# Cross-attention followed by a top-two mixture-of-experts feed-forward layer

A Trainium2 kernel in raw Bass, and a series of changes to it. Each change is traced through the code, then its result is given.

The kernel handles 2048 tokens as 16 tiles of 128, in four groups of four tiles. A head runs the attention of the first group tile by tile through a staggered pipeline of stages, and each later group's attention is interleaved with the expert loop of the group before it. The tensor engine does transposes and products into eight named PSUM banks, the scalar engine evacuates part of the results and applies the exponential and the ReLU, the vector engine does statistics, masking, gating and accumulation, and Pool builds constants and takes part of the elementwise work. Every order between engines comes from explicit semaphores with counted waits. Dependences inside the vector engine go through the `Chain` helper, which counts its marks on `dve_chain` and waits for the running total, or through other semaphores that the engine raises and waits on itself.

## The inputs

The reference program's inputs, by name, type and shape:

~~~text
x: float32 [32, 64, 128]
ctx_1024: float32 [32, 64, 128]
L0_xattn_Wq: float32 [128, 128]
L0_ffn_gate_W: float32 [128, 8]
L0_ffn_W1: float32 [8, 128, 256]
L0_ffn_b1: float32 [8, 256]
L0_ffn_W2: float32 [8, 256, 128]
L0_ffn_b2: float32 [8, 128]
~~~

## The kernel

This version passes the check below.

~~~python
import concourse.bass as bass
from concourse import mybir
from contextlib import ExitStack
fp32 = mybir.dt.float32
fp16 = mybir.dt.float16
i32 = mybir.dt.int32
ALU = mybir.AluOpType
ACT = mybir.ActivationFunctionType
AX = mybir.AxisListType
class Chain:
    def __init__(self, engine, semaphore, base=0):
        self.engine, self.semaphore, self.base, self.count = engine, semaphore, base, 0
    def mark(self, instruction):
        instruction.then_inc(self.semaphore, 1)
        self.count += 1
    def wait(self):
        self.engine.wait_ge(self.semaphore, self.base + self.count)
    def link(self, instruction, meanwhile=None):
        self.mark(instruction)
        if meanwhile:
            meanwhile()
        self.wait()
def xattn_moe(nc, x, ctx, wq, gate_w, w1, b1, w2, b2, out):
    P = 128
    BATCH, SEQ, D = x.shape
    E, _, HID = w1.shape
    TOKENS = BATCH * SEQ
    TILES = TOKENS // P
    TG = 4
    GROUPS = TILES // TG
    GT = TG * P
    C = HID // P
    EPS = 1e-5
    SCALE = float(D) ** -0.5
    MASKED = 1e30
    SX, SW, SH = 16.0, 64.0, 16.0
    FULL = (0, 3, 6)
    FULL_LAST = (0, 7)
    HB = 2 * C
    Y_FREE = 2
    PAIRS = E // 2
    NB2 = 3 * 32
    x_v = x.rearrange("b s d -> (b s) d").rearrange("(t p) d -> p t d", p=P)
    ctx_v = ctx.rearrange("b s d -> (b s) d").rearrange("(t p) d -> p t d", p=P)
    out_v = out.rearrange("b s d -> (b s) d").rearrange("(t p) d -> p t d", p=P)
    w1_v = w1.rearrange("e d h -> d e h")
    w2_v = w2.rearrange("e (c p) n -> p (e c) n", p=P)
    def is_split(g, e):
        return e not in (FULL_LAST if isinstance(g, int) and g == GROUPS - 1 else FULL)
    def splits(g, e):
        return g * (E - len(FULL)) + sum(is_split(g, i) for i in range(e + 1))
    stack = ExitStack()
    with stack:
        def sb(name, shape, dt=fp32):
            return stack.enter_context(nc.sbuf_tensor(name, shape, dt))
        def bank(name):
            return stack.enter_context(nc.psum_tensor(name, [P, 512], fp32))
        def sem(name):
            return stack.enter_context(nc.semaphore(name))
        x_sb = sb("x_sb", [P, TILES, D])
        ctx_sb = sb("ctx_sb", [P, TG, D])
        wq_sb = sb("wq_sb", [P, D])
        gate_sb = sb("gate_sb", [P, E])
        b1_rows = sb("b1_rows", [E * C, P])
        b2_rows = sb("b2_rows", [NB2, D])
        w1_sb = sb("w1_sb", [P, E, HID])
        w2_sb = sb("w2_sb", [P, E, C, D])
        ident = sb("ident", [P, P])
        ident16 = sb("ident16", [P, P], fp16)
        mask = sb("mask", [P, P])
        restart = sb("restart", [P, TG, E])
        half = sb("half", [P, TILES])
        gram = sb("gram", [P, D])
        wqT = sb("wqT", [P, D])
        b1T = sb("b1T", [P, 2, E * C])
        w1_hi = sb("w1_hi", [P, E, HID], fp16)
        w1_lo = sb("w1_lo", [P, E, HID], fp16)
        w2_hi = sb("w2_hi", [P, E, C, D], fp16)
        w2_lo = sb("w2_lo", [P, E, C, D], fp16)
        gate_hi = sb("gate_hi", [P, E], fp16)
        gate_lo = sb("gate_lo", [P, E], fp16)
        b2_cat = sb("b2_cat", [NB2, D], fp16)
        stats = sb("stats", [P, TILES, 6])
        mv = sb("mv", [P, TILES, 2])
        rstd = sb("rstd", [P, TILES])
        xn = sb("xn", [P, TG, D])
        xnT = sb("xnT", [P, TG, P])
        ctxT = sb("ctxT", [P, TG, P])
        gT = sb("gT", [P, TG, P])
        neg_s = sb("neg_s", [P, TG, P])
        neg_max = sb("neg_max", [P, TG])
        probs = sb("probs", [P, TG, P])
        row_sum = sb("row_sum", [P, TG])
        inv_sum = sb("inv_sum", [P, TG])
        probsT = sb("probsT", [P, TG, P])
        uT = sb("uT", [P, TG, P])
        x1 = sb("x1", [P, TG, D])
        stats2 = sb("stats2", [P, TG, 6])
        mv2 = sb("mv2", [P, TG, 2])
        var2 = sb("var2", [P, TG])
        rstd2 = sb("rstd2", [P, TG])
        xf = sb("xf", [P, TG, D])
        logits = sb("logits", [P, TG, E])
        top8 = sb("top8", [P, TG, 8])
        below = sb("below", [P, TG, E])
        gate_exp = sb("gate_exp", [P, TG, E])
        is_second = sb("is_second", [P, TG, E])
        nth = sb("nth", [P, TG, E])
        one_above = sb("one_above", [P, TG])
        above = sb("above", [P, TG, E])
        chosen = sb("chosen", [P, TG, E])
        sum_two = sb("sum_two", [P, TG])
        sum_all = sb("sum_all", [P, TG])
        inv_two = sb("inv_two", [P, TG])
        weight = sb("weight", [P, TG, E])
        weight_y = sb("weight_y", [P, TG, E])
        weight_cat = sb("weight_cat", [P, TG, NB2], fp16)
        weight_catT = sb("weight_catT", [NB2, TG, P], fp16)
        x_hi = sb("x_hi", [P, GROUPS, GT], fp16)
        x_lo = sb("x_lo", [P, GROUPS, GT], fp16)
        h = sb("h", [P, HB, GT])
        h_hi = sb("h_hi", [P, HB, GT], fp16)
        h_lo = sb("h_lo", [P, HB, GT], fp16)
        acc = sb("acc", [P, TILES, D])
        psA, psB, psC, psD = (bank(f"ps{c}") for c in "ABCD")
        psH = [bank(f"psH{i}") for i in range(2)]
        psY = [bank(f"psY{i}") for i in range(2)]
        LOOP_BANKS = {"xnT": psA, "ctxT": psB, "gT": psC, "scores": psA, "probsT": psB, "uT": psC, "attn": psA,
                      "xfT": psB}
        own = [(psH[0], psH[1]), (psC, psD), (psA, psB), (psY[0], psY[1])]
        HEAD_BANKS = [{"xnT": i, "ctxT": j, "gT": j, "scores": i, "probsT": j, "uT": i, "attn": j, "xfT": i}
                      for i, j in own]
        LAST_BANKS = (psY[1], psA, psB, psC)
        ALL = range(TG)
        def n_is_last(g, e):
            return isinstance(g, int) and g * E + e == GROUPS * E - 1
        wq_in, small_in = sem("wq_in"), sem("small_in")
        x_in, ctx_in = [sem("x_in0"), sem("x_in_rest")], sem("ctx_in")
        w1_in = [sem(f"w1_in{p}") for p in range(PAIRS)]
        w2_in = [sem(f"w2_in{p}") for p in range(PAIRS)]
        out_done = sem("out_done")
        const_zero, const_ready = sem("const_zero"), sem("const_ready")
        prep_ps, gram_ready, wqT_ready = sem("prep_ps"), sem("gram_ready"), sem("wqT_ready")
        b1_ready, small_hi, small_lo = sem("b1_ready"), sem("small_hi"), sem("small_lo")
        w1hi_ready, w1lo_ready = sem("w1hi_ready"), sem("w1lo_ready")
        w2hi_ready, w2lo_ready = sem("w2hi_ready"), sem("w2lo_ready")
        var_ready, rstd_ready, xn_ready = sem("var_ready"), sem("rstd_ready"), sem("xn_ready")
        xnT_ps, xnT_ready, ctxT_ps, ctxT_ready = sem("xnT_ps"), sem("xnT_ready"), sem("ctxT_ps"), sem("ctxT_ready")
        gT_ps, gT_ready, scores_ps, neg_ready = sem("gT_ps"), sem("gT_ready"), sem("scores_ps"), sem("neg_ready")
        probs_ready, probsT_ps, probsT_ready = sem("probs_ready"), sem("probsT_ps"), sem("probsT_ready")
        uT_ps, uT_ready, attn_ps = sem("uT_ps"), sem("uT_ready"), sem("attn_ps")
        x1_ready, var2_ready, rstd2_ready = sem("x1_ready"), sem("var2_ready"), sem("rstd2_ready")
        xf_ready, xfT_ps, xhi_ready, xlo_ready = sem("xf_ready"), sem("xfT_ps"), sem("xhi_ready"), sem("xlo_ready")
        base_ready = sem("base_ready")
        logits_ps, below_ready, gate_exp_ready = sem("logits_ps"), sem("below_ready"), sem("gate_exp_ready")
        cat_ready, catT_ps, catT_ready, b2_ps, b2_added = (
            sem("cat_ready"), sem("catT_ps"), sem("catT_ready"), sem("b2_ps"), sem("b2_added"))
        z_ps, h_ready, hlo0_ready, hlo_ready = sem("z_ps"), sem("h_ready"), sem("hlo0_ready"), sem("hlo_ready")
        y_ps, y_used = sem("y_ps"), sem("y_used")
        dve_chain, centred = sem("dve_chain"), sem("centred")
        block = stack.enter_context(nc.Block())
        def tiles(t):
            return t[:, :].rearrange("p (t n) -> p t n", n=P)
        CAT_T, B2_PRODUCT, B2_ADD = 3, 4, 5
        XN_T, GRAM, SCORES, MAX, EXPS, PROBS_T, CONTEXT, VALUES = 1, 2, 3, 3, 3, 5, 6, 7
        RESIDUAL, NORM2, XF_T, X_LO, LOGITS, GATE_TOP = 7, 8, 11, 11, 14, 14
        def head(stages, order=ALL):
            for wave in range(max(stages) + TG):
                for t in order:
                    if wave - t in stages:
                        stages[wave - t](t)
        def run(steps, slot):
            for at, step in steps:
                if at == slot:
                    step()
        def over(ap, n):
            return ap.unsqueeze(2).broadcast_to([P, TG, n])
        @block.sync
        def _(sp):
            sp.dma_start(x_sb[:, 0:TG, :], x_v[:, 0:TG, :]).then_inc(x_in[0], 16)
            sp.dma_start(ctx_sb[:, :, :], ctx_v[:, 0:TG, :]).then_inc(ctx_in, 16)
            def weights(p):
                e = slice(2 * p, 2 * p + 2)
                sp.dma_start(w1_sb[:, e, :], w1_v[:, e, :]).then_inc(w1_in[p], 16)
                sp.dma_start(w2_sb[:, e, :, :].rearrange("p e c n -> p (e c) n"),
                             w2_v[:, 2 * p * C:(2 * p + 2) * C, :]).then_inc(w2_in[p], 16)
            weights(0)
            sp.dma_start(x_sb[:, TG:, :], x_v[:, TG:, :]).then_inc(x_in[1], 16)
            sp.dma_start(gate_sb[:, :], gate_w).then_inc(small_in, 16)
            sp.dma_start(b1_rows[:, :], b1.rearrange("e (c p) -> (e c) p", p=P)).then_inc(small_in, 16)
            for q in range(3):
                sp.dma_start(b2_rows[32 * q:32 * q + E, :], b2).then_inc(small_in, 16)
            for p in range(1, PAIRS):
                weights(p)
            def next_context(a):
                sp.wait_ge(uT_ps, a * TG)
                sp.dma_start(ctx_sb[:, :, :], ctx_v[:, bass.ts(a, TG), :]).then_inc(ctx_in, 16)
            def store(g):
                sp.wait_ge(y_used, Y_FREE + (g + 1) * E)
                sp.dma_start(out_v[:, bass.ts(g, TG), :], acc[:, bass.ts(g, TG), :]).then_inc(out_done, 16)
            next_context(1)
            for g in range(0, GROUPS - 2):
                next_context(g + 2)
                store(g)
            store(GROUPS - 2)
            for t in range(0, TG, 2):
                i = (GROUPS - 1) * TG + t
                sp.wait_ge(y_used, Y_FREE + GROUPS * E - 1 + t + 2)
                sp.dma_start(out_v[:, i:i + 2, :], acc[:, i:i + 2, :]).then_inc(out_done, 16)
            sp.wait_ge(out_done, 16 * (GROUPS - 1 + TG // 2))
        @block.tensor
        def _(pe):
            def transposes(bank, src, ts, ready, wait=lambda t: None):
                for t in ts:
                    wait(t)
                    nc.tensor.transpose(tiles(bank)[:, t, :], src[:, t, :], ident[:, :]).then_inc(ready, 1)
            def xn_transposes(a, ts, banks):
                transposes(banks["xnT"], xn, ts, xnT_ps, lambda t: pe.wait_ge(xn_ready, a * TG + t + 1))
            def ctx_transposes(a, ts, banks):
                transposes(banks["ctxT"], ctx_sb, ts, ctxT_ps)
            def gram_product(a, ts, banks):
                pe.wait_ge(xnT_ready, a * TG + ts[-1] + 1)
                cols = slice(ts[0] * P, (ts[-1] + 1) * P)
                nc.tensor.matmul(banks["gT"][:, cols], gram[:, :], xnT[:, ts[0]:ts[-1] + 1, :], start=True,
                                 stop=True).then_inc(gT_ps, len(ts))
            def score_product(a, ts, banks):
                pe.wait_ge(gT_ready, a * TG + ts[-1] + 1)
                pe.wait_ge(ctxT_ready, a * TG + ts[-1] + 1)
                for t in ts:
                    nc.tensor.matmul(tiles(banks["scores"])[:, t, :], gT[:, t, :], ctxT[:, t, :], start=True,
                                     stop=True).then_inc(scores_ps, 1)
            def probs_transposes(a, ts, banks):
                transposes(banks["probsT"], probs, ts, probsT_ps, lambda t: pe.wait_ge(probs_ready, a * TG + t + 1))
            def context_product(a, ts, banks):
                pe.wait_ge(probsT_ready, a * TG + ts[-1] + 1)
                for t in ts:
                    nc.tensor.matmul(tiles(banks["uT"])[:, t, :], ctx_sb[:, t, :], probsT[:, t, :], start=True,
                                     stop=True).then_inc(uT_ps, 1)
            def value_product(a, ts, banks):
                pe.wait_ge(uT_ready, a * TG + ts[-1] + 1)
                for t in ts:
                    nc.tensor.matmul(tiles(banks["attn"])[:, t, :], uT[:, t, :], wqT[:, :], start=True,
                                     stop=True).then_inc(attn_ps, 1)
            def xf_transposes(a, ts, banks):
                transposes(banks["xfT"], xf, ts, xfT_ps, lambda t: pe.wait_ge(xf_ready, a * TG + t + 1))
            def logit_product(a):
                pe.wait_ge(xlo_ready, (a + 1) * TG)
                for t in range(TG):
                    o = psC[:, t * E:(t + 1) * E]
                    hi, lo = (v[:, a, t * P:(t + 1) * P] for v in (x_hi, x_lo))
                    nc.tensor.matmul(o, hi, gate_hi[:, :], start=True, stop=False)
                    nc.tensor.matmul(o, hi, gate_lo[:, :], start=False, stop=False)
                    last = nc.tensor.matmul(o, lo, gate_hi[:, :], start=False, stop=True)
                last.then_inc(logits_ps, 1)
            cat_ps = psD[0:NB2, 0:TG * P // 2].bitcast(fp16).rearrange("p (t n) -> p t n", n=P)
            def cat_transposes(g):
                pe.wait_ge(cat_ready, g + 1)
                for t in range(TG):
                    last = nc.tensor.transpose(cat_ps[:, t, :], weight_cat[:, t, :], ident16[:, :])
                last.then_inc(catT_ps, 1)
            def b2_product(g):
                pe.wait_ge(catT_ready, g + 1)
                for t in range(TG):
                    last = nc.tensor.matmul(tiles(psD)[:, t, :], weight_catT[:, t, :], b2_cat[:, :],
                                            start=True, stop=True)
                last.then_inc(b2_ps, 1)
            def hidden_product(g, e):
                u = (g * E + e) * C
                if e == 0:
                    pe.wait_ge(xlo_ready, (g + 1) * TG)
                pe.wait_ge(w1lo_ready, e // 2 + 1)
                for c in range(C):
                    pe.wait_ge(h_ready, u + c - 1)
                    w = slice(c * P, (c + 1) * P)
                    nc.tensor.matmul(psH[c][:, :], w1_hi[:, e, w], x_hi[:, g, :], start=True, stop=False)
                    nc.tensor.matmul(psH[c][:, :], w1_hi[:, e, w], x_lo[:, g, :], start=False, stop=False)
                    nc.tensor.matmul(psH[c][:, :], w1_lo[:, e, w], x_hi[:, g, :], start=False,
                                     stop=True).then_inc(z_ps, 1)
            def output_product(g, e):
                n = g * E + e
                i = e % 2
                if is_split(g, e):
                    pe.wait_ge(w2lo_ready, e // 2 + 1)
                    pe.wait_ge(hlo_ready, splits(g, e))
                    pe.wait_ge(hlo0_ready, splits(g, e))
                else:
                    pe.wait_ge(w2_in[e // 2], 16)
                    pe.wait_ge(h_ready, (n + 1) * C)
                pe.wait_ge(y_used, n + 1)
                last_expert = n_is_last(g, e)
                for t in range(TG):
                    o = LAST_BANKS[t][:, 0:D] if last_expert else tiles(psY[i])[:, t, :]
                    tok = slice(t * P, (t + 1) * P)
                    for c in range(C):
                        first, final = c == 0, c == C - 1
                        if is_split(g, e):
                            nc.tensor.matmul(o, h_hi[:, C * i + c, tok], w2_hi[:, e, c, :], start=first, stop=False)
                            nc.tensor.matmul(o, h_hi[:, C * i + c, tok], w2_lo[:, e, c, :], start=False, stop=False)
                            last = nc.tensor.matmul(o, h_lo[:, C * i + c, tok], w2_hi[:, e, c, :], start=False, stop=final)
                        else:
                            last = nc.tensor.matmul(o, h[:, C * i + c, tok], w2_sb[:, e, c, :], start=first,
                                                    stop=final)
                    if last_expert:
                        last.then_inc(y_ps, 1)
                if not last_expert:
                    last.then_inc(y_ps, 1)
            def group(g, attention):
                a, banks = g + 1, LOOP_BANKS
                def ctx_step():
                    pe.wait_ge(ctx_in, 16 * (a + 1))
                    ctx_transposes(a, ALL, banks)
                def gram_step():
                    pe.wait_ge(below_ready, a)
                    gram_product(a, ALL, banks)
                steps = [(CAT_T, lambda: cat_transposes(g)), (B2_PRODUCT, lambda: b2_product(g))]
                if attention:
                    steps += [(XN_T, lambda: xn_transposes(a, ALL, banks)), (XN_T, ctx_step),
                              (GRAM, gram_step),
                              (SCORES, lambda: score_product(a, ALL, banks)),
                              (PROBS_T, lambda: probs_transposes(a, ALL, banks)),
                              (CONTEXT, lambda: context_product(a, ALL, banks)), (VALUES, lambda: value_product(a, ALL, banks)),
                              (XF_T, lambda: xf_transposes(a, ALL, banks)), (LOGITS, lambda: logit_product(a))]
                for e in range(E):
                    if e < E - 1:
                        hidden_product(g, e + 1)
                    elif attention:
                        hidden_product(g + 1, 0)
                    run(steps, 2 * e)
                    output_product(g, e)
                    run(steps, 2 * e + 1)
            pe.wait_ge(const_ready, 1)
            pe.wait_ge(wq_in, 16)
            nc.tensor.matmul(psY[1][:, 0:D], wq_sb[:, :], wq_sb[:, :], start=True, stop=True)
            nc.tensor.transpose(psY[1][:, D:2 * D], wq_sb[:, :], ident[:, :]).then_inc(prep_ps, 1)
            def both_transposes(t):
                banks = HEAD_BANKS[t]
                if t == 0:
                    pe.wait_ge(ctx_in, 16)
                ctx_transposes(0, [t], banks)
                xn_transposes(0, [t], banks)
            def first_gram(t):
                if t == 0:
                    pe.wait_ge(wqT_ready, 1)
                gram_product(0, [t], HEAD_BANKS[t])
            def stage(product):
                return lambda t: product(0, [t], HEAD_BANKS[t])
            head({0: both_transposes, 1: first_gram, 2: stage(score_product), 3: stage(probs_transposes),
                  4: stage(context_product), 5: stage(value_product), 9: stage(xf_transposes)})
            pe.wait_ge(x1_ready, 2)
            pe.wait_ge(small_in, 16 * 5)
            nc.tensor.transpose(psD[:, 0:E * C], b1_rows[:, :], ident[0:E * C, 0:E * C]).then_inc(prep_ps, 1)
            pe.wait_ge(w1lo_ready, 1)
            for t in range(TG):
                pe.wait_ge(xlo_ready, t + 1)
                tok = slice(t * P, (t + 1) * P)
                for c in range(C):
                    w = slice(c * P, (c + 1) * P)
                    nc.tensor.matmul(psH[c][:, tok], w1_hi[:, 0, w], x_hi[:, 0, tok], start=True, stop=False)
                    nc.tensor.matmul(psH[c][:, tok], w1_hi[:, 0, w], x_lo[:, 0, tok], start=False, stop=False)
                    last = nc.tensor.matmul(psH[c][:, tok], w1_lo[:, 0, w], x_hi[:, 0, tok], start=False, stop=True)
                    if t == TG - 1:
                        last.then_inc(z_ps, 1)
            pe.wait_ge(small_lo, 1)
            logit_product(0)
            for g in range(0, GROUPS - 1):
                group(g, True)
            group(GROUPS - 1, False)
        @block.scalar
        def _(act):
            def copy(dst, src, ready, scale=1.0):
                nc.scalar.activation(dst, src, ACT.Copy, scale=scale).then_inc(ready, 1)
            def evacuate(dst, bank, ps, ready, scale=1.0):
                def step(a, ts, banks):
                    act.wait_ge(ps, a * TG + ts[-1] + 1)
                    v = slice(ts[0], ts[-1] + 1)
                    nc.scalar.activation(dst[:, v, :], tiles(banks[bank])[:, v, :], ACT.Copy,
                                         scale=scale).then_inc(ready, len(ts))
                return step
            xn_out = evacuate(xnT, "xnT", xnT_ps, xnT_ready)
            ctx_out = evacuate(ctxT, "ctxT", ctxT_ps, ctxT_ready)
            gram_out = evacuate(gT, "gT", gT_ps, gT_ready)
            probs_out = evacuate(probsT, "probsT", probsT_ps, probsT_ready)
            context_out = evacuate(uT, "uT", uT_ps, uT_ready)
            def softmax(a, ts, banks):
                for t in ts:
                    act.wait_ge(neg_ready, a * TG + t + 1)
                    nc.scalar.activation(probs[:, t, :], neg_s[:, t, :], ACT.Exp, bias=neg_max[:, t:t + 1],
                                         scale=-1.0, accum_out=row_sum[:, t:t + 1]).then_inc(probs_ready, 1)
            def x_hi_part(a, ts, banks):
                act.wait_ge(xfT_ps, a * TG + ts[-1] + 1)
                cols = slice(ts[0] * P, (ts[-1] + 1) * P)
                nc.scalar.activation(x_hi[:, a, cols], banks["xfT"][:, cols], ACT.Copy,
                                     scale=SX).then_inc(xhi_ready, len(ts))
            def gate_exps(a):
                act.wait_ge(below_ready, a + 1)
                nc.scalar.activation(gate_exp[:, :, :], below[:, :, :], ACT.Exp).then_inc(gate_exp_ready, 1)
            cat_ps = psD[0:NB2, 0:TG * P // 2].bitcast(fp16).rearrange("p (t n) -> p t n", n=P)
            def cat_out(g):
                act.wait_ge(catT_ps, g + 1)
                copy(weight_catT[:, :, :], cat_ps, catT_ready)
            def hidden_relu(g, e):
                n = g * E + e
                for c in range(C):
                    act.wait_ge(z_ps, n * C + c + 1)
                    scale = SH / (SX * SW) if is_split(g, e) else 1.0
                    bias = b1T[:, int(is_split(g, e)), e * C + c:e * C + c + 1]
                    if is_split(g, e):
                        nc.scalar.activation(h_hi[:, C * (e % 2) + c, :], psH[c][:, :], ACT.Relu, bias=bias, scale=scale)
                    nc.scalar.activation(h[:, C * (e % 2) + c, :], psH[c][:, :], ACT.Relu, bias=bias,
                                         scale=scale).then_inc(h_ready, 1)
            def group(g, attention):
                a = g + 1
                steps = [(CAT_T, lambda: cat_out(g))]
                banks = LOOP_BANKS
                if attention:
                    steps += [(XN_T, lambda: xn_out(a, ALL, banks)), (XN_T, lambda: ctx_out(a, ALL, banks)),
                              (GRAM, lambda: gram_out(a, ALL, banks)), (EXPS, lambda: softmax(a, ALL, banks)),
                              (PROBS_T, lambda: probs_out(a, ALL, banks)),
                              (CONTEXT, lambda: context_out(a, ALL, banks)),
                              (XF_T, lambda: x_hi_part(a, ALL, banks)), (GATE_TOP, lambda: gate_exps(a))]
                for e in range(E):
                    if e < E - 1:
                        hidden_relu(g, e + 1)
                    elif attention:
                        hidden_relu(g + 1, 0)
                    run(steps, 2 * e)
                    run(steps, 2 * e + 1)
            act.dma_start(wq_sb[:, :], wq).then_inc(wq_in, 16)
            def w1_hi_part(p):
                act.wait_ge(w1_in[p], 16)
                copy(w1_hi[:, 2 * p:2 * p + 2, :], w1_sb[:, 2 * p:2 * p + 2, :], w1hi_ready, scale=SW)
            def w2_hi_part(p):
                act.wait_ge(w2_in[p], 16)
                copy(w2_hi[:, 2 * p:2 * p + 2, :, :], w2_sb[:, 2 * p:2 * p + 2, :, :], w2hi_ready, scale=SW)
            act.wait_ge(prep_ps, 1)
            copy(gram[:, :], psY[1][:, 0:D], gram_ready, scale=-SCALE)
            copy(wqT[:, :], psY[1][:, D:2 * D], wqT_ready)
            def both_out(t):
                ctx_out(0, [t], HEAD_BANKS[t])
                xn_out(0, [t], HEAD_BANKS[t])
            def stage(step):
                return lambda t: step(0, [t], HEAD_BANKS[t])
            def second_weights(t):
                if t == 0:
                    w1_hi_part(1)
                    w2_hi_part(1)
            head({0: both_out, 1: stage(gram_out), 2: stage(softmax), 3: stage(probs_out),
                  4: stage(context_out), 8: second_weights, 9: stage(x_hi_part)})
            act.wait_ge(prep_ps, 2)
            nc.scalar.activation(b1T[:, 0, :], psD[:, 0:E * C], ACT.Copy, scale=SX * SW)
            copy(b1T[:, 1, :], psD[:, 0:E * C], b1_ready, scale=SH)
            act.wait_ge(b1_ready, 1)
            w1_hi_part(2)
            w2_hi_part(2)
            hidden_relu(0, 0)
            gate_exps(0)
            w1_hi_part(3)
            w2_hi_part(3)
            for g in range(0, GROUPS - 1):
                group(g, True)
            group(GROUPS - 1, False)
        @block.gpsimd
        def _(pool):
            nc.gpsimd.memset(ident[:, :], 0.0).then_inc(const_zero, 1)
            nc.gpsimd.memset(ident16[:, :], 0.0).then_inc(const_zero, 1)
            nc.gpsimd.memset(mask[:, :], 0.0).then_inc(const_zero, 1)
            pool.wait_ge(const_zero, 3)
            nc.gpsimd.affine_select(out=ident[:, :], in_=ident[:, :], compare_op=ALU.not_equal, fill=1.0, base=0,
                                    pattern=[[-1, P]], channel_multiplier=1).then_inc(const_ready, 1)
            nc.gpsimd.affine_select(out=ident16[:, :], in_=ident16[:, :], compare_op=ALU.not_equal, fill=1.0,
                                    base=0, pattern=[[-1, P]], channel_multiplier=1).then_inc(const_zero, 1)
            nc.gpsimd.affine_select(out=mask[:, :], in_=mask[:, :], compare_op=ALU.is_ge, fill=MASKED, base=0,
                                    pattern=[[-1, P]], channel_multiplier=1).then_inc(const_zero, 1)
            pool.wait_ge(const_zero, 5)
            nc.gpsimd.memset(mask[SEQ:P, 0:SEQ], MASKED).then_inc(const_zero, 1)
            pool.wait_ge(const_zero, 6)
            nc.gpsimd.memset(restart[:, :, :], 1.0).then_inc(const_zero, 1)
            pool.wait_ge(const_zero, 7)
            nc.gpsimd.memset(restart[:, :, 0:1], 0.0)
            nc.gpsimd.memset(half[:, :], -0.5).then_inc(const_ready, 1)
            nc.gpsimd.memset(weight_cat[:, :, :], 0.0).then_inc(const_ready, 1)
            nc.gpsimd.memset(b2_cat[:, :], 0.0).then_inc(const_ready, 1)
            pool.wait_ge(const_ready, 4)
            def attention_rstd(a, ts):
                v = slice(ts[0], ts[-1] + 1)
                pool.wait_ge(var2_ready, a * TG + ts[-1] + 1)
                nc.gpsimd.tensor_tensor(rstd2[:, v], var2[:, v], half[:, v], ALU.pow).then_inc(rstd2_ready, len(ts))
            def first_rstd(t, n):
                nc.gpsimd.tensor_tensor(rstd[:, bass.ds(t, n)], mv[:, bass.ds(t, n), 1], half[:, 0:n],
                                        ALU.pow).then_inc(rstd_ready, n)
            def first_norm(a):
                mean, inv = (over(v, D) for v in (mv[:, bass.ts(a, TG), 0], rstd[:, bass.ts(a, TG)]))
                first_rstd(a * TG, TG)
                nc.gpsimd.tensor_tensor(xn[:, :, :], x_sb[:, bass.ts(a, TG), :], mean, ALU.subtract).then_inc(centred, 1)
                pool.wait_ge(centred, a)
                pool.wait_ge(rstd_ready, (a + 1) * TG)
                nc.gpsimd.tensor_tensor(xn[:, :, :], xn[:, :, :], inv, ALU.mult).then_inc(xn_ready, TG)
            def base_sum(a):
                pool.wait_ge(xf_ready, (a + 1) * TG)
                nc.gpsimd.tensor_tensor(acc[:, bass.ts(a, TG), :], x1[:, :, :], xf[:, :, :],
                                        ALU.add).then_inc(base_ready, 1)
            def hidden_lo0(g, e):
                if is_split(g, e):
                    i = C * (e % 2)
                    pool.wait_ge(h_ready, (g * E + e) * C + 1)
                    nc.gpsimd.tensor_tensor(h_lo[:, i, :], h[:, i, :], h_hi[:, i, :],
                                            ALU.subtract).then_inc(hlo0_ready, 1)
            def group(g, attention):
                a = g + 1
                steps = [(NORM2, lambda: attention_rstd(a, ALL)), (XF_T, lambda: base_sum(a))] if attention else []
                if attention:
                    first_norm(a)
                for e in range(E):
                    if e < E - 1:
                        hidden_lo0(g, e + 1)
                    elif attention:
                        hidden_lo0(g + 1, 0)
                    run(steps, 2 * e)
                    run(steps, 2 * e + 1)
            for t in range(TG):
                pool.wait_ge(var_ready, t + 1)
                first_rstd(t, 1)
            pool.wait_ge(w1_in[0], 16)
            nc.gpsimd.tensor_scalar(w1_hi[:, 0:2, :], w1_sb[:, 0:2, :], SW, None, ALU.mult).then_inc(w1hi_ready, 1)
            pool.wait_ge(w2_in[0], 16)
            nc.gpsimd.tensor_scalar(w2_hi[:, 0:2, :, :], w2_sb[:, 0:2, :, :], SW, None,
                                    ALU.mult).then_inc(w2hi_ready, 1)
            for t in range(TG):
                attention_rstd(0, [t])
            base_sum(0)
            hidden_lo0(0, 0)
            pool.wait_ge(var_ready, TILES)
            for g in range(0, GROUPS - 1):
                group(g, True)
            group(GROUPS - 1, False)
        @block.vector
        def _(dve):
            def row_stats(t):
                return nc.vector.bn_stats(stats[:, t, :], x_sb[:, t, :])
            def mean_and_var(t0, t1, chain):
                for t in range(t0, t1):
                    last = nc.vector.bn_aggr(mv[:, t, :], stats[:, t, :])
                chain.link(last)
                nc.vector.tensor_scalar(mv[:, t0:t1, 1], mv[:, t0:t1, 1], EPS, None, ALU.add).then_inc(var_ready, t1 - t0)
            def first_norm(t):
                dve.wait_ge(rstd_ready, t + 1)
                nc.vector.tensor_scalar(xn[:, t, :], x_sb[:, t, :], mv[:, t, 0:1], rstd[:, t:t + 1],
                                        ALU.subtract, ALU.mult).then_inc(xn_ready, 1)
            def mask_and_max(a, ts, banks):
                dve.wait_ge(scores_ps, a * TG + ts[-1] + 1)
                for t in ts:
                    nc.vector.tensor_tensor_reduce(
                        out=neg_s[:, t, :], in0=tiles(banks["scores"])[:, t, :], in1=mask[:, :], scale=1.0,
                        scalar=3e38, op0=ALU.add, op1=ALU.min,
                        accum_out=neg_max[:, t:t + 1]).then_inc(neg_ready, 1)
            def invert_sums(a, ts, chain):
                v = slice(ts[0], ts[-1] + 1)
                dve.wait_ge(probs_ready, a * TG + ts[-1] + 1)
                chain.mark(nc.vector.reciprocal(inv_sum[:, v], row_sum[:, v]))
            def residual_and_norm(a, ts, banks, chain):
                v = slice(ts[0], ts[-1] + 1)
                chain.wait()
                dve.wait_ge(attn_ps, a * TG + ts[-1] + 1)
                for t in ts:
                    last = nc.vector.scalar_tensor_tensor(
                        out=x1[:, t, :], in0=tiles(banks["attn"])[:, t, :], scalar=inv_sum[:, t:t + 1],
                        in1=x_sb[:, a * TG + t, :], op0=ALU.mult, op1=ALU.add)
                last.then_inc(x1_ready, len(ts))
                dve.wait_ge(x1_ready, a * TG + ts[-1] + 1)
                for t in ts:
                    last = nc.vector.bn_stats(stats2[:, t, :], x1[:, t, :])
                chain.link(last)
                for t in ts:
                    last = nc.vector.bn_aggr(mv2[:, t, :], stats2[:, t, :])
                chain.link(last)
                nc.vector.tensor_scalar(var2[:, v], mv2[:, v, 1], EPS, None, ALU.add).then_inc(var2_ready, len(ts))
            def second_norm(a, ts):
                for t in ts:
                    dve.wait_ge(rstd2_ready, a * TG + t + 1)
                    nc.vector.tensor_scalar(xf[:, t, :], x1[:, t, :], mv2[:, t, 0:1], rstd2[:, t:t + 1],
                                            ALU.subtract, ALU.mult).then_inc(xf_ready, 1)
            def x_lo_part(a, ts, banks):
                dve.wait_ge(xhi_ready, a * TG + ts[-1] + 1)
                cols = slice(ts[0] * P, (ts[-1] + 1) * P)
                nc.vector.scalar_tensor_tensor(out=x_lo[:, a, cols], in0=banks["xfT"][:, cols], scalar=SX,
                                               in1=x_hi[:, a, cols], op0=ALU.mult,
                                               op1=ALU.subtract).then_inc(xlo_ready, len(ts))
            first, second = top8[:, :, 0], top8[:, :, 1]
            TT = nc.vector.tensor_tensor
            def gate_top(a, chain):
                dve.wait_ge(logits_ps, a + 1)
                chain.link(nc.vector.tensor_scalar(logits[:, :, :], psC[:, 0:TG * E].rearrange("p (t e) -> p t e", e=E),
                                                   1.0 / (SX * SW), None, ALU.mult))
                for t in range(TG):
                    last = nc.vector.max(top8[:, t, :], logits[:, t, :])
                chain.link(last)
                TT(below[:, :, :], logits[:, :, :], over(first, E), ALU.subtract).then_inc(below_ready, 1)
                TT(is_second[:, :, :], logits[:, :, :], over(second, E), ALU.is_equal)
                TT(one_above[:, :], first, second, ALU.is_gt)
                chain.link(TT(above[:, :, :], logits[:, :, :], over(second, E), ALU.is_gt))
            def gate_choice(a, chain, meanwhile):
                between = meanwhile or [None] * 4
                chain.link(nc.vector.tensor_tensor_scan(
                    nth[:, :, :].rearrange("p t e -> p (t e)"), restart[:, :, :].rearrange("p t e -> p (t e)"),
                    is_second[:, :, :].rearrange("p t e -> p (t e)"), 0.0, ALU.mult, ALU.add), between[0])
                chain.link(TT(nth[:, :, :], nth[:, :, :], over(one_above[:, :], E), ALU.add), between[1])
                chain.link(nc.vector.scalar_tensor_tensor(out=chosen[:, :, :], in0=nth[:, :, :], scalar=2.0,
                                                          in1=is_second[:, :, :], op0=ALU.is_le, op1=ALU.mult),
                           between[2])
                chain.link(TT(chosen[:, :, :], chosen[:, :, :], above[:, :, :], ALU.add), between[3])
            def gate_weights(a, chain):
                dve.wait_ge(gate_exp_ready, a + 1)
                chain.link(TT(chosen[:, :, :], chosen[:, :, :], gate_exp[:, :, :], ALU.mult))
                nc.vector.reduce_sum(sum_two[:, :], chosen[:, :, :], axis=AX.X)
                chain.link(nc.vector.reduce_sum(sum_all[:, :], gate_exp[:, :, :], axis=AX.X))
                chain.link(nc.vector.scalar_tensor_tensor(out=sum_two[:, :], in0=sum_all[:, :], scalar=1e-8,
                                                          in1=sum_two[:, :], op0=ALU.mult, op1=ALU.add))
                chain.link(nc.vector.reciprocal(inv_two[:, :], sum_two[:, :]))
                chain.link(TT(weight[:, :, :], chosen[:, :, :], over(inv_two[:, :], E), ALU.mult))
                dve.wait_ge(y_used, Y_FREE + a * E)
                nc.vector.tensor_scalar(weight_y[:, :, :], weight[:, :, :], 1.0 / (SH * SW), None, ALU.mult)
                nc.vector.tensor_scalar(weight_cat[:, :, 64:64 + E], weight[:, :, :], SX, None, ALU.mult)
                chain.link(nc.vector.tensor_scalar(weight_cat[:, :, 0:E], weight[:, :, :], SX, None, ALU.mult))
                nc.vector.scalar_tensor_tensor(out=weight_cat[:, :, 32:32 + E], in0=weight[:, :, :], scalar=SX,
                                               in1=weight_cat[:, :, 0:E], op0=ALU.mult,
                                               op1=ALU.subtract).then_inc(cat_ready, 1)
                dve.wait_ge(cat_ready, a + 1)
            def hidden_lo(g, e):
                if is_split(g, e):
                    i = C * (e % 2) + 1
                    dve.wait_ge(h_ready, (g * E + e + 1) * C)
                    nc.vector.tensor_tensor(h_lo[:, i, :], h[:, i, :], h_hi[:, i, :],
                                            ALU.subtract).then_inc(hlo_ready, 1)
            def add_expert(g, e):
                n = g * E + e
                dve.wait_ge(y_ps, n + 1)
                if e == 0:
                    dve.wait_ge(base_ready, g + 1)
                else:
                    dve.wait_ge(y_used, Y_FREE + n)
                for t in range(TG):
                    o = acc[:, g * TG + t, :]
                    y = tiles(psY[e % 2])[:, t, :]
                    if n_is_last(g, e):
                        dve.wait_ge(y_ps, n + t + 1)
                        y = LAST_BANKS[t][:, 0:D]
                    last = nc.vector.scalar_tensor_tensor(out=o, in0=y, scalar=weight_y[:, t, e:e + 1], in1=o,
                                                          op0=ALU.mult, op1=ALU.add)
                    if n_is_last(g, e):
                        last.then_inc(y_used, 1)
                if not n_is_last(g, e):
                    last.then_inc(y_used, 1)
            def add_b2(g):
                dve.wait_ge(b2_ps, g + 1)
                dve.wait_ge(y_used, Y_FREE + g * E + 3)
                o = acc[:, bass.ts(g, TG), :]
                nc.vector.scalar_tensor_tensor(out=o, in0=tiles(psD), scalar=1.0 / (SX * SW), in1=o,
                                               op0=ALU.mult, op1=ALU.add).then_inc(b2_added, 1)
                dve.wait_ge(b2_added, g + 1)
            LINKS = 2 + 14
            def group(g, attention, chain):
                a = g + 1
                steps = [(B2_ADD, lambda: add_b2(g))]
                if attention:
                    banks = LOOP_BANKS
                    steps += [(MAX, lambda: mask_and_max(a, ALL, banks)),
                              (RESIDUAL, lambda: invert_sums(a, ALL, chain)), (RESIDUAL, lambda: residual_and_norm(a, ALL, banks, chain)),
                              (NORM2, lambda: second_norm(a, ALL)), (X_LO, lambda: x_lo_part(a, ALL, banks)),
                              (GATE_TOP, lambda: gate_top(a, chain))]
                gate_choice(g, chain, [lambda: hidden_lo(g, 1), None, None, None])
                gate_weights(g, chain)
                for e in range(E):
                    if 0 < e < E - 1:
                        hidden_lo(g, e + 1)
                    elif e and attention:
                        hidden_lo(g + 1, 0)
                    run(steps, 2 * e)
                    add_expert(g, e)
                    run(steps, 2 * e + 1)
            dve.sem_inc(y_used, Y_FREE)
            chain = Chain(dve, dve_chain)
            dve.wait_ge(x_in[0], 16)
            for t in range(TG):
                chain.link(row_stats(t))
                mean_and_var(t, t + 1, chain)
            for t in range(TG):
                first_norm(t)
            def first_residual(t):
                residual_and_norm(0, [t], HEAD_BANKS[t], chain)
            dve.wait_ge(small_in, 16 * 5)
            dve.wait_ge(const_ready, 4)
            nc.vector.tensor_scalar(gate_hi[:, :], gate_sb[:, :], SW, None, ALU.mult)
            rows = [slice(32 * q, 32 * q + E) for q in range(3)]
            for r in rows:
                last = nc.vector.tensor_scalar(b2_cat[r, :], b2_rows[r, :], SW, None, ALU.mult)
            last.then_inc(small_hi, 1)
            dve.wait_ge(small_hi, 1)
            nc.vector.scalar_tensor_tensor(out=gate_lo[:, :], in0=gate_sb[:, :], scalar=SW, in1=gate_hi[:, :],
                                           op0=ALU.mult, op1=ALU.subtract)
            nc.vector.scalar_tensor_tensor(out=b2_cat[rows[2], :], in0=b2_rows[rows[2], :], scalar=SW,
                                           in1=b2_cat[rows[2], :], op0=ALU.mult,
                                           op1=ALU.subtract).then_inc(small_lo, 1)
            def w1_lo_part(p):
                dve.wait_ge(w1hi_ready, p + 1)
                w = (slice(None), slice(2 * p, 2 * p + 2), slice(None))
                nc.vector.scalar_tensor_tensor(out=w1_lo[w], in0=w1_sb[w], scalar=SW, in1=w1_hi[w],
                                               op0=ALU.mult, op1=ALU.subtract).then_inc(w1lo_ready, 1)
            def w2_lo_part(p):
                dve.wait_ge(w2hi_ready, p + 1)
                w = (slice(None), slice(2 * p, 2 * p + 2), slice(None), slice(None))
                nc.vector.scalar_tensor_tensor(out=w2_lo[w], in0=w2_sb[w], scalar=SW, in1=w2_hi[w],
                                               op0=ALU.mult, op1=ALU.subtract).then_inc(w2lo_ready, 1)
            def more_stats(t):
                if t == 0:
                    dve.wait_ge(x_in[1], 16)
                for i in range(GROUPS - 1):
                    row_stats(TG + (GROUPS - 1) * t + i)
            def first_parts(t):
                invert_sums(0, [t], chain)
                if t == 0:
                    w1_lo_part(0)
            def first_max(t):
                mask_and_max(0, [t], HEAD_BANKS[t])
                if t < TG - 1:
                    more_stats(t + 1)
            more_stats(0)
            head({2: first_max, 4: first_parts, 5: first_residual,
                  7: lambda t: second_norm(0, [t]), 10: lambda t: x_lo_part(0, [t], HEAD_BANKS[t])}, order=ALL[::-1])
            w2_lo_part(0)
            w1_lo_part(1)
            w2_lo_part(1)
            mean_and_var(TG, TILES, chain)
            hidden_lo(0, 0)
            gate_top(0, chain)
            for p in range(2, PAIRS):
                w1_lo_part(p)
                w2_lo_part(p)
            LINKS_BEFORE = chain.count
            for g in range(0, GROUPS - 1):
                inner = Chain(dve, dve_chain, LINKS_BEFORE + g * LINKS)
                group(g, True, inner)
                assert inner.count == LINKS, inner.count
            group(GROUPS - 1, False, Chain(dve, dve_chain, LINKS_BEFORE + (GROUPS - 1) * LINKS))
_INS = ['x', 'ctx_1024', 'L0_xattn_Wq', 'L0_ffn_gate_W', 'L0_ffn_W1', 'L0_ffn_b1', 'L0_ffn_W2', 'L0_ffn_b2']
_OUTS = [((32, 64, 128), 'float32')]
def kernel(**inputs):
    import numpy as _np
    import concourse.bacc as _bacc
    from concourse import mybir as _mybir
    from concourse.bass_utils import run_bass_kernel_spmd as _run
    nc = _bacc.Bacc("TRN2", target_bir_lowering=False, num_devices=1)
    arrays, args = {}, []
    for name in _INS:
        a = _np.ascontiguousarray(inputs[name])
        arrays[f"in_{name}_dram"] = a
        args.append(nc.dram_tensor(f"in_{name}_dram", a.shape, _mybir.dt.from_np(a.dtype), kind="ExternalInput").ap())
    for i, (shape, dtype) in enumerate(_OUTS):
        dt = _mybir.dt.from_np(_np.dtype(dtype))
        args.append(nc.dram_tensor(f"out_{i}_dram", shape, dt, kind="ExternalOutput").ap())
    xattn_moe(nc, *args)
    r = _run(nc, [arrays], core_ids=[0])
    return r.results[0]["out_0_dram"]
~~~

## The check

Each version is built for the chip and then run in the instruction-level simulator with its race detector on. The run must end, and the outputs must be finite and agree with the reference within bounds. A version can fail by a data race (a PSUM bank conflict among them), a semaphore race, a deadlock, NaN or inf, wrong values, a read of memory that it has not written, or a refusal by the build. The simulator fills memory that was never written with NaN and refuses most reads of bytes that still belong to an earlier tile.

## Change 1, to the kernel above

~~~diff
--- before.py
+++ after.py
@@ -38,6 +38,7 @@
     FULL_LAST = (0, 7)
     HB = 2 * C
     Y_FREE = 2
+    WARM_UP = 9
     PAIRS = E // 2
     NB2 = 3 * 32
     x_v = x.rearrange("b s d -> (b s) d").rearrange("(t p) d -> p t d", p=P)
@@ -687,19 +688,6 @@
                 first_norm(t)
             def first_residual(t):
                 residual_and_norm(0, [t], HEAD_BANKS[t], chain)
-            dve.wait_ge(small_in, 16 * 5)
-            dve.wait_ge(const_ready, 4)
-            nc.vector.tensor_scalar(gate_hi[:, :], gate_sb[:, :], SW, None, ALU.mult)
-            rows = [slice(32 * q, 32 * q + E) for q in range(3)]
-            for r in rows:
-                last = nc.vector.tensor_scalar(b2_cat[r, :], b2_rows[r, :], SW, None, ALU.mult)
-            last.then_inc(small_hi, 1)
-            dve.wait_ge(small_hi, 1)
-            nc.vector.scalar_tensor_tensor(out=gate_lo[:, :], in0=gate_sb[:, :], scalar=SW, in1=gate_hi[:, :],
-                                           op0=ALU.mult, op1=ALU.subtract)
-            nc.vector.scalar_tensor_tensor(out=b2_cat[rows[2], :], in0=b2_rows[rows[2], :], scalar=SW,
-                                           in1=b2_cat[rows[2], :], op0=ALU.mult,
-                                           op1=ALU.subtract).then_inc(small_lo, 1)
             def w1_lo_part(p):
                 dve.wait_ge(w1hi_ready, p + 1)
                 w = (slice(None), slice(2 * p, 2 * p + 2), slice(None))
@@ -710,25 +698,37 @@
                 w = (slice(None), slice(2 * p, 2 * p + 2), slice(None), slice(None))
                 nc.vector.scalar_tensor_tensor(out=w2_lo[w], in0=w2_sb[w], scalar=SW, in1=w2_hi[w],
                                                op0=ALU.mult, op1=ALU.subtract).then_inc(w2lo_ready, 1)
-            def more_stats(t):
-                if t == 0:
-                    dve.wait_ge(x_in[1], 16)
+            def small_parts():
+                dve.wait_ge(small_in, 16 * 5)
+                dve.wait_ge(const_ready, 4)
+                nc.vector.tensor_scalar(gate_hi[:, :], gate_sb[:, :], SW, None, ALU.mult)
+                rows = [slice(32 * q, 32 * q + E) for q in range(3)]
+                for r in rows:
+                    last = nc.vector.tensor_scalar(b2_cat[r, :], b2_rows[r, :], SW, None, ALU.mult)
+                last.then_inc(small_hi, 1)
+                dve.wait_ge(small_hi, 1)
+                nc.vector.scalar_tensor_tensor(out=gate_lo[:, :], in0=gate_sb[:, :], scalar=SW, in1=gate_hi[:, :],
+                                               op0=ALU.mult, op1=ALU.subtract)
+                nc.vector.scalar_tensor_tensor(out=b2_cat[rows[2], :], in0=b2_rows[rows[2], :], scalar=SW,
+                                               in1=b2_cat[rows[2], :], op0=ALU.mult,
+                                               op1=ALU.subtract).then_inc(small_lo, 1)
+            def more_stats(n):
+                dve.wait_ge(x_in[1], 16)
                 for i in range(GROUPS - 1):
-                    row_stats(TG + (GROUPS - 1) * t + i)
-            def first_parts(t):
-                invert_sums(0, [t], chain)
-                if t == 0:
-                    w1_lo_part(0)
+                    last = row_stats(TG + (GROUPS - 1) * n + i)
+                return last
             def first_max(t):
                 mask_and_max(0, [t], HEAD_BANKS[t])
-                if t < TG - 1:
-                    more_stats(t + 1)
-            more_stats(0)
-            head({2: first_max, 4: first_parts, 5: first_residual,
+                for part in ([small_parts], [lambda: more_stats(0), lambda: more_stats(1)],
+                             [lambda: w1_lo_part(0), lambda: more_stats(2)], [])[t]:
+                    part()
+            head({2: first_max, 4: lambda t: invert_sums(0, [t], chain), 5: first_residual,
                   7: lambda t: second_norm(0, [t]), 10: lambda t: x_lo_part(0, [t], HEAD_BANKS[t])}, order=ALL[::-1])
+            chain.mark(more_stats(3))
             w2_lo_part(0)
             w1_lo_part(1)
             w2_lo_part(1)
+            chain.wait()
             mean_and_var(TG, TILES, chain)
             hidden_lo(0, 0)
             gate_top(0, chain)
~~~

The change moves the `gate_hi`/`b2_cat` preparation, `w1_lo_part(0)` and the remaining row statistics into or after the `first_max` steps, marks the last statistics on `chain`, and adds an unused `WARM_UP`. Two things are to be checked: whether every `bn_stats` write to `stats` has finished before `mean_and_var(TG, TILES, chain)` reads it, and whether `mask` is complete before the first `mask_and_max` reads it.

`more_stats(n)` issues three `row_stats` on tiles `TG + (GROUPS - 1) * n + i`, so n = 0 to 3 covers tiles 4 to 15 once each, behind `dve.wait_ge(x_in[1], 16)`. Calls 0 to 2 sit in `first_max`, call 3 after `head`. `chain.mark(more_stats(3))` hangs an increment on the last of the twelve `bn_stats`, and `chain.wait()`, directly before `mean_and_var`, waits for a count that includes it. The Trainium skill's PSUM page states that the VectorE queue is strict FIFO, so the other eleven writes lie before that increment. `bn_aggr` reads finished rows, and `LINKS_BEFORE = chain.count` absorbs the extra mark.

Pool's last write to `mask` is `memset(mask[SEQ:P, 0:SEQ], MASKED)`, which brings `const_zero` to 6. Pool passes `pool.wait_ge(const_zero, 6)` before any `first_rstd`. The vector engine's own wait on `const_ready` now follows the first `mask_and_max`, but `first_norm` waits on `rstd_ready` earlier, and only `first_rstd` raises that. `mask` is therefore complete. `logit_product(0)` still follows `pe.wait_ge(small_lo, 1)`, so the moved gate preparation is ordered as well.

Verdict: it passes the check.

Result: the version passed the check.

## Change 2, to the kernel above

~~~diff
--- before.py
+++ after.py
@@ -729,6 +729,7 @@
             w2_lo_part(0)
             w1_lo_part(1)
             w2_lo_part(1)
+            more_stats(3)
             mean_and_var(TG, TILES, chain)
             hidden_lo(0, 0)
             gate_top(0, chain)
~~~

The change adds a call `more_stats(3)` on the vector engine, between `w2_lo_part(1)` and `mean_and_var(TG, TILES, chain)`. Two things are to be checked: whether the `stats` rows written by the added call have landed before `bn_aggr` reads them, and whether the `x_sb` tiles that the added call reads have arrived under `x_in[1]` by then.

`more_stats(3)` issues `row_stats` on `TG + (GROUPS - 1) * t + i`, which is 4 + 9 + i, so three `bn_stats` write `stats` rows 13 to 15. None of them carries a `then_inc`. The next line enters `mean_and_var(TG, TILES, chain)`, whose first instructions are `bn_aggr` over rows 4 to 15; its `chain.link` comes only after that loop. The last waits ahead of the reads stand in `w2_lo_part(1)` and earlier, all before the added writes.

The Trainium skill's VectorE page says that the drain between two vector instructions does not make a same-engine read-after-write safe. No semaphore therefore orders the writes of rows 13 to 15 before `bn_aggr` reads them, which is a data race on `stats`. On a chip the values would not change, because `first_max(2)` already wrote these rows from the same tiles.

The added call has `t == 3` and skips the wait on `x_in[1]`. `more_stats(0)`, earlier on this engine, waited for the full 16, and nothing rewrites `x_sb`, so that place holds. The detector stops the version at `stats`.

Verdict: it fails with a data race.

Result: the version failed with a data race.

~~~text
RaceCondition: Single-core race (core 0)
READ(stats) without proper synchronization with prior op WRITE(stats) which is DVE instruction #75, but this READ is only synchronized with DVE instructions through #67.
Prior Instruction I-1988 : DVE BNStats out=[dt.float32@stats_set+78:[[96, 128], [1, 6]]] in=[dt.float32@x_sb_set+1664:[[2048, 128], [1, 128]]] 
Current Instruction I-2000 : DVE BNStatsAggregate out=[dt.float32@mv_set+26:[[32, 128], [1, 2]]] in=[dt.float32@stats_set+78:[[96, 128], [1, 6]]] 
~~~

## Change 3, to the kernel above

~~~diff
--- before.py
+++ after.py
@@ -38,6 +38,7 @@
     FULL_LAST = (0, 7)
     HB = 2 * C
     Y_FREE = 2
+    WARM_UP = 9
     PAIRS = E // 2
     NB2 = 3 * 32
     x_v = x.rearrange("b s d -> (b s) d").rearrange("(t p) d -> p t d", p=P)
@@ -70,6 +71,7 @@
         mask = sb("mask", [P, P])
         restart = sb("restart", [P, TG, E])
         half = sb("half", [P, TILES])
+        warm = sb("warm", [P, 4 * P], fp16)
         gram = sb("gram", [P, D])
         wqT = sb("wqT", [P, D])
         b1T = sb("b1T", [P, 2, E * C])
@@ -139,6 +141,7 @@
         w1_in = [sem(f"w1_in{p}") for p in range(PAIRS)]
         w2_in = [sem(f"w2_in{p}") for p in range(PAIRS)]
         out_done = sem("out_done")
+        warm_zero = sem("warm_zero")
         const_zero, const_ready = sem("const_zero"), sem("const_ready")
         prep_ps, gram_ready, wqT_ready = sem("prep_ps"), sem("gram_ready"), sem("wqT_ready")
         b1_ready, small_hi, small_lo = sem("b1_ready"), sem("small_hi"), sem("small_lo")
@@ -328,6 +331,9 @@
                     run(steps, 2 * e)
                     output_product(g, e)
                     run(steps, 2 * e + 1)
+            pe.wait_ge(warm_zero, 1)
+            for _ in range(WARM_UP):
+                nc.tensor.matmul(psA[:, :], warm[:, 0:P], warm[:, :], start=True, stop=True)
             pe.wait_ge(const_ready, 1)
             pe.wait_ge(wq_in, 16)
             nc.tensor.matmul(psY[1][:, 0:D], wq_sb[:, :], wq_sb[:, :], start=True, stop=True)
@@ -677,6 +683,7 @@
                     run(steps, 2 * e)
                     add_expert(g, e)
                     run(steps, 2 * e + 1)
+            nc.vector.memset(warm[:, :], 0.0).then_inc(warm_zero, 1)
             dve.sem_inc(y_used, Y_FREE)
             chain = Chain(dve, dve_chain)
             dve.wait_ge(x_in[0], 16)
~~~

The change adds an fp16 buffer `warm`, zeroed by the vector engine under `warm_zero`, and nine matmuls from it into `psA` before the tensor engine's first product. Two things are to be checked: whether the `memset` of `warm` has finished before the first of those matmuls reads it, and whether every later reader of `psA` sees only values written after those matmuls.

`warm` is [128, 512] fp16, and `nc.vector.memset(warm[:, :], 0.0)` covers all of it as the vector engine's first instruction, with no wait ahead of it. Its `then_inc(warm_zero, 1)` is attached to the memset itself, so it fires on completion. `pe.wait_ge(warm_zero, 1)` stands before the loop: one increment, one wait. All nine matmuls read finished zeros, and nothing writes `warm` again.

Each matmul fills the 512 fp32 columns of `psA`, one bank, with `start=True`, and leaves 0.0 there. The first reader is `xn_out` for tile 2, whose `HEAD_BANKS` entry uses `psA`; it waits for `xnT_ps` to reach 3, an increment on the transpose that writes those columns. The Trainium skill's PSUM page states that matmuls start and complete in program order, so the nine have finished by then and no engine reads the bank beside them.

Later readers of `psA` wait on `scores_ps`, `uT_ps`, `xfT_ps`, `xnT_ps`, `attn_ps` or `y_ps`, or, in `x_lo_part`, on `xhi_ready`, which is raised after the wait on `xfT_ps`. Each follows a transpose or a group opened with `start=True` on exactly the columns read, so no warm-up value is consumed.

Verdict: it passes the check.

Result: the version passed the check.
